# MoE phase: four gather buffers for expert rows, all slot lists loaded up front, residual reloads moved later

A Trainium2 kernel in raw Bass, reviewed for correctness before it was run.

## The reference

~~~python
import numpy as np
import jax
import jax.numpy as jnp
def _softmax(x, axis=-1):
    return jax.nn.softmax(x, axis=axis)
def _gelu(x):
    return jax.nn.gelu(x, approximate=True)
def _silu(x):
    return jax.nn.silu(x)
def _sigmoid(x):
    return jax.nn.sigmoid(x)
def _layernorm(x, axis=-1, eps=1e-05):
    m = jnp.mean(x, axis=axis, keepdims=True)
    v = jnp.var(x, axis=axis, keepdims=True)
    return (x - m) / jnp.sqrt(v + eps)
def _scatter_add(tgt, idx, src, axis=0):
    return tgt.at[idx].add(src)
def _segment_sum(src, seg, n):
    return jax.ops.segment_sum(src, seg, n)
kernel_name = 'mk_recurrent_d1_jaxref_r8_9f6400'
def setup_inputs(seed: int=0):
    np.random.seed(seed)
    _w = jnp.asarray
    def _L0_attn_setup():
        import jax, jax.numpy as jnp
        import numpy as np
        E = 256
        H = 16
        HD = E // H
        CKV = 64
        CQ = 192
        RD = 64
        SCALE = 1.0 / np.sqrt(HD + RD)
        def _rope(qr, kr, offset=0):
            s = qr.shape[2]
            t = jnp.arange(offset, offset + s, dtype=jnp.float32)
            inv_freq = 1.0 / 10000.0 ** (jnp.arange(0, RD, 2, dtype=jnp.float32) / RD)
            freqs = t[:, None] * inv_freq[None, :]
            cos = jnp.concatenate([jnp.cos(freqs)] * 2, axis=-1)
            sin = jnp.concatenate([jnp.sin(freqs)] * 2, axis=-1)
            def rot(x):
                x1, x2 = (x[..., :RD // 2], x[..., RD // 2:])
                return jnp.concatenate([-x2, x1], axis=-1)
            return (qr * cos + rot(qr) * sin, kr * cos + rot(kr) * sin)
        key = jax.random.key(seed)
        ks = jax.random.split(key, 10)
        def w(k, out_d, in_d):
            return jax.random.normal(k, (out_d, in_d), jnp.float32) * (1.0 / np.sqrt(in_d))
        return {'x': jax.random.normal(ks[0], (2, 256, E), jnp.float32), 'w_dq': w(ks[1], CQ, E), 'w_uq': w(ks[2], H * HD, CQ), 'w_dkv': w(ks[3], CKV, E), 'w_uk': w(ks[4], H * HD, CKV), 'w_uv': w(ks[5], H * HD, CKV), 'w_qr': w(ks[6], H * RD, CQ), 'w_kr': w(ks[7], H * RD, E), 'w_out': w(ks[8], E, E)}
    _L0_attn_in = _L0_attn_setup()
    def _L0_ffn_setup():
        import jax, jax.numpy as jnp
        import numpy as np
        B, S, HID = (2, 256, 256)
        NUM_HEADS = 16
        HEAD_DIM = HID // NUM_HEADS
        NUM_EXPERTS = 8
        TOP_K = 2
        INTER = 512
        EPS = 1e-05
        def _rmsnorm(x, w, eps=EPS):
            return x * jax.lax.rsqrt(jnp.mean(x * x, axis=-1, keepdims=True) + eps) * w
        def _moe(x_flat, Wr, Wg, Wu, Wd):
            T = x_flat.shape[0]
            logits = x_flat @ Wr.T
            top_logits, top_idx = jax.lax.top_k(logits, TOP_K)
            probs = jax.nn.softmax(top_logits, axis=-1)
            cw = jnp.zeros((T, NUM_EXPERTS), x_flat.dtype)
            cw = cw.at[jnp.arange(T)[:, None], top_idx].add(probs)
            hg = jnp.einsum('eih,th->eti', Wg, x_flat)
            hu = jnp.einsum('eih,th->eti', Wu, x_flat)
            y = jnp.einsum('ehi,eti->eth', Wd, jax.nn.silu(hg) * hu)
            return jnp.einsum('eth,te->th', y, cw)
        key = jax.random.key(seed)
        ks = jax.random.split(key, 12)
        sd_h = 1.0 / np.sqrt(HID)
        sd_i = 1.0 / np.sqrt(INTER)
        return {'x': jax.random.normal(ks[0], (B, S, HID), jnp.float32), 'Wq': jax.random.normal(ks[1], (HID, HID), jnp.float32) * sd_h, 'Wk': jax.random.normal(ks[2], (HID, HID), jnp.float32) * sd_h, 'Wv': jax.random.normal(ks[3], (HID, HID), jnp.float32) * sd_h, 'Wo': jax.random.normal(ks[4], (HID, HID), jnp.float32) * sd_h, 'w_ln1': jnp.ones((HID,), jnp.float32), 'w_ln2': jnp.ones((HID,), jnp.float32), 'Wr': jax.random.normal(ks[5], (NUM_EXPERTS, HID), jnp.float32) * sd_h, 'Wg': jax.random.normal(ks[6], (NUM_EXPERTS, INTER, HID), jnp.float32) * sd_h, 'Wu': jax.random.normal(ks[7], (NUM_EXPERTS, INTER, HID), jnp.float32) * sd_h, 'Wd': jax.random.normal(ks[8], (NUM_EXPERTS, HID, INTER), jnp.float32) * sd_i}
    _L0_ffn_in = _L0_ffn_setup()
    _d = {'L0_attn_x': _L0_attn_in['x'], 'L0_attn_w_dq': _L0_attn_in['w_dq'], 'L0_attn_w_uq': _L0_attn_in['w_uq'], 'L0_attn_w_dkv': _L0_attn_in['w_dkv'], 'L0_attn_w_uk': _L0_attn_in['w_uk'], 'L0_attn_w_uv': _L0_attn_in['w_uv'], 'L0_attn_w_qr': _L0_attn_in['w_qr'], 'L0_attn_w_kr': _L0_attn_in['w_kr'], 'L0_attn_w_out': _L0_attn_in['w_out'], 'L0_ffn_Wq': _L0_ffn_in['Wq'], 'L0_ffn_Wk': _L0_ffn_in['Wk'], 'L0_ffn_Wv': _L0_ffn_in['Wv'], 'L0_ffn_Wo': _L0_ffn_in['Wo'], 'L0_ffn_w_ln1': _L0_ffn_in['w_ln1'], 'L0_ffn_w_ln2': _L0_ffn_in['w_ln2'], 'L0_ffn_Wr': _L0_ffn_in['Wr'], 'L0_ffn_Wg': _L0_ffn_in['Wg'], 'L0_ffn_Wu': _L0_ffn_in['Wu'], 'L0_ffn_Wd': _L0_ffn_in['Wd']}
    _x0 = _d['L0_attn_x']
    _d['L0_attn_x'] = jax.random.normal(jax.random.fold_in(jax.random.key(seed), 1), (8, 256, 256), dtype=_x0.dtype)
    del _x0
    return _d
def reference(L0_attn_x, L0_attn_w_dq, L0_attn_w_uq, L0_attn_w_dkv, L0_attn_w_uk, L0_attn_w_uv, L0_attn_w_qr, L0_attn_w_kr, L0_attn_w_out, L0_ffn_Wq, L0_ffn_Wk, L0_ffn_Wv, L0_ffn_Wo, L0_ffn_w_ln1, L0_ffn_w_ln2, L0_ffn_Wr, L0_ffn_Wg, L0_ffn_Wu, L0_ffn_Wd):
    def _L0_attn_ref(x, w_dq, w_uq, w_dkv, w_uk, w_uv, w_qr, w_kr, w_out):
        import jax, jax.numpy as jnp
        import numpy as np
        E = 256
        H = 16
        HD = E // H
        CKV = 64
        CQ = 192
        RD = 64
        SCALE = 1.0 / np.sqrt(HD + RD)
        def _rope(qr, kr, offset=0):
            s = qr.shape[2]
            t = jnp.arange(offset, offset + s, dtype=jnp.float32)
            inv_freq = 1.0 / 10000.0 ** (jnp.arange(0, RD, 2, dtype=jnp.float32) / RD)
            freqs = t[:, None] * inv_freq[None, :]
            cos = jnp.concatenate([jnp.cos(freqs)] * 2, axis=-1)
            sin = jnp.concatenate([jnp.sin(freqs)] * 2, axis=-1)
            def rot(x):
                x1, x2 = (x[..., :RD // 2], x[..., RD // 2:])
                return jnp.concatenate([-x2, x1], axis=-1)
            return (qr * cos + rot(qr) * sin, kr * cos + rot(kr) * sin)
        b, s, _ = x.shape
        c_q = x @ w_dq.T
        q_c = (c_q @ w_uq.T).reshape(b, s, H, HD).transpose(0, 2, 1, 3)
        c_kv = x @ w_dkv.T
        k_c = (c_kv @ w_uk.T).reshape(b, s, H, HD).transpose(0, 2, 1, 3)
        v = (c_kv @ w_uv.T).reshape(b, s, H, HD).transpose(0, 2, 1, 3)
        q_r = (c_q @ w_qr.T).reshape(b, s, H, RD).transpose(0, 2, 1, 3)
        k_r = (x @ w_kr.T).reshape(b, s, H, RD).transpose(0, 2, 1, 3)
        q_r, k_r = _rope(q_r, k_r, offset=0)
        q = jnp.concatenate([q_c, q_r], axis=-1)
        k = jnp.concatenate([k_c, k_r], axis=-1)
        attn = jnp.einsum('bhqd,bhkd->bhqk', q, k) * SCALE
        mask = jnp.triu(jnp.full((s, s), -jnp.inf, jnp.float32), k=1)
        attn = jax.nn.softmax((attn + mask).astype(jnp.float32), axis=-1).astype(q.dtype)
        out = jnp.einsum('bhqk,bhkd->bhqd', attn, v)
        out = out.transpose(0, 2, 1, 3).reshape(b, s, H * HD)
        return out @ w_out.T
    def _L0_ffn_ref(x, Wq, Wk, Wv, Wo, w_ln1, w_ln2, Wr, Wg, Wu, Wd):
        import jax, jax.numpy as jnp
        import numpy as np
        B, S, HID = (2, 256, 256)
        NUM_HEADS = 16
        HEAD_DIM = HID // NUM_HEADS
        NUM_EXPERTS = 8
        TOP_K = 2
        INTER = 512
        EPS = 1e-05
        def _rmsnorm(x, w, eps=EPS):
            return x * jax.lax.rsqrt(jnp.mean(x * x, axis=-1, keepdims=True) + eps) * w
        def _moe(x_flat, Wr, Wg, Wu, Wd):
            T = x_flat.shape[0]
            logits = x_flat @ Wr.T
            top_logits, top_idx = jax.lax.top_k(logits, TOP_K)
            probs = jax.nn.softmax(top_logits, axis=-1)
            cw = jnp.zeros((T, NUM_EXPERTS), x_flat.dtype)
            cw = cw.at[jnp.arange(T)[:, None], top_idx].add(probs)
            hg = jnp.einsum('eih,th->eti', Wg, x_flat)
            hu = jnp.einsum('eih,th->eti', Wu, x_flat)
            y = jnp.einsum('ehi,eti->eth', Wd, jax.nn.silu(hg) * hu)
            return jnp.einsum('eth,te->th', y, cw)
        b, s, hid = x.shape
        residual = x
        xn = _rmsnorm(x, w_ln1)
        q = (xn @ Wq.T).reshape(b, s, NUM_HEADS, HEAD_DIM)
        k = (xn @ Wk.T).reshape(b, s, NUM_HEADS, HEAD_DIM)
        v = (xn @ Wv.T).reshape(b, s, NUM_HEADS, HEAD_DIM)
        scale = 1.0 / np.sqrt(HEAD_DIM)
        attn = jnp.einsum('bqhd,bkhd->bhqk', q, k) * scale
        causal = jnp.tril(jnp.ones((s, s), bool))
        attn = jnp.where(causal[None, None], attn, -jnp.inf)
        attn = jax.nn.softmax(attn, axis=-1)
        h = jnp.einsum('bhqk,bkhd->bqhd', attn, v).reshape(b, s, hid)
        x = residual + h @ Wo.T
        residual = x
        xn = _rmsnorm(x, w_ln2)
        moe_out = _moe(xn.reshape(-1, hid), Wr, Wg, Wu, Wd).reshape(b, s, hid)
        return residual + moe_out
    x = L0_attn_x
    xn = _layernorm(x, axis=-1)
    s = _L0_attn_ref(xn, L0_attn_w_dq, L0_attn_w_uq, L0_attn_w_dkv, L0_attn_w_uk, L0_attn_w_uv, L0_attn_w_qr, L0_attn_w_kr, L0_attn_w_out)
    g = _silu(_L0_ffn_ref(xn, L0_ffn_Wq, L0_ffn_Wk, L0_ffn_Wv, L0_ffn_Wo, L0_ffn_w_ln1, L0_ffn_w_ln2, L0_ffn_Wr, L0_ffn_Wg, L0_ffn_Wu, L0_ffn_Wd))
    x = x + s * g
    return x
_drawn_inputs = setup_inputs
def setup_inputs(seed=0):
    import zlib
    import numpy as np
    out = dict(_drawn_inputs(seed))
    spreads = {'L0_ffn_w_ln1': (1.0, 0.2), 'L0_ffn_w_ln2': (1.0, 0.2)}
    factors = {}
    for name, (base, spread) in spreads.items():
        noise = np.random.default_rng([zlib.crc32(name.encode()), seed]).standard_normal(out[name].shape)
        drawn = base * np.exp(spread * noise) if base else spread * noise
        out[name] = jnp.asarray(drawn.astype(out[name].dtype))
    for name, factor in factors.items():
        out[name] = (out[name] * factor).astype(out[name].dtype)
    return out
~~~

## The kernel before

This version passed the check below.

Parts that the change does not touch are left out, as marked.

~~~python
from contextlib import ExitStack
import numpy as np
import concourse.bass as bass
from concourse import mybir
F32 = mybir.dt.float32
F32R = mybir.dt.float32r
BF16 = mybir.dt.bfloat16
U32 = mybir.dt.uint32
ALU = mybir.AluOpType
ACT = mybir.ActivationFunctionType
AX = mybir.AxisListType
P = 128
B, S, E = 8, 256, 256
H, D, RD = 16, 16, 64
CQ, CKV = 192, 64
RT = CQ // 2
NE, FF = 8, 512
T = B * S
TT = T // P
ET = E // P
HW = RD + D
MROW = HW
G = 4
NG = H // G
PADV = 32
ST = 64
MROW2 = 3 * D
V1 = D
QC, KC, VC = 0, H * HW, 2 * H * HW
Q2C = VC + H * D
V2C = Q2C + 2 * H * D
WC = V2C + H * D
CH = G * HW
EPS = 1e-5
BIG = -1e30
BOUND = 1e30
IT = FF // P
TC = 512
NC = T // TC
WG, WU, WD = 0, ET * FF, 2 * ET * FF
WE = WD + IT * E
I32 = mybir.dt.int32
BS = 256
BT = BS // P
NSTAT = NE
NDYN = (2 * T) // BS - 1
NB = NSTAT + NDYN
REGION = T
SLOTS = NE * REGION + (NDYN + 1) * BS
YROWS = 2 * T + SLOTS
STEPS = REGION // BS - 1
C_IOTA = 0
C_BASE = C_IOTA + NE
C_IDS = C_BASE + NE
C_THR = C_IDS + 8
C_TRI = C_THR + STEPS
C_J = C_TRI + NE * NE
C_ROW = C_J + NDYN
C_ALL = C_ROW + NDYN
def wait(engine, semaphore, value):
    if not isinstance(value, int) or value > 0:
        engine.wait_ge(semaphore, value)
def build(nc, x, w_cols, w_dq, w_uqr, w_dkv, w_ukv, w_out, w_o, w_ln1, w_ln2, w_r, w_experts,
          cosines, sines, ident, mask, mask_t, seen_t, upper, route_c, slots, out):
    ctx = ExitStack()
    with ctx:
        def sb(name, shape, dt=F32, stack=ctx):
            return stack.enter_context(nc.sbuf_tensor(name, shape, dt))
        def sem(name):
            return ctx.enter_context(nc.semaphore(name))
        xn = sb("xn", [P, TT, E])
        s_dram = nc.dram_tensor("mla_branch", (T, E), F32).ap()
        s_view = s_dram.rearrange("(t p) e -> p t e", p=P)
        idf = sb("idf", [P, P])
        ln2 = sb("ln2", [P, ET])
        wr = sb("wr", [P, ET, NE])
# ... lines 77 to 81 left out
        x2n = nc.dram_tensor("x2_normalised", (T, E), F32).ap()
        slot = nc.dram_tensor("slots", (SLOTS, 4), U32).ap()
        ys = nc.dram_tensor("expert_rows", (YROWS, E), F32).ap()
# ... lines 85 to 134 left out
        qt = sb("qt", [P, H, S], F32, early)
        kt = sb("kt", [P, H, S], F32, early)
        seen = sb("seen", [P, 1, P], F32, late)
        idb = sb("idb", [P, P], BF16, late)
        maskb = sb("maskb", [P, 2, P], BF16, late)
        wo1 = sb("wo1", [P, ET, E], F32, late)
        wo2 = sb("wo2", [P, ET, E], F32, late)
        qt2 = sb("qt2", [P, H, S], F32R, late)
        kt2 = sb("kt2", [P, H // 2, S], F32R, late)
        v2 = sb("v2", [P, 2, H, PADV], F32, late)
        ex = sb("ex", [P, 2 * G, 3 * P], F32, late)
        ov = sb("ov", [P, NG, S], F32, late)
        stats = ov[:, 0, 0:TT * 6].rearrange("p (t c) -> p t c", c=6)
        rec = sb("rec", [P, 2, H], F32, late)
        otk = sb("otk", [P, 2, H, D], F32, late)
        xb2 = otk[:, :, :, :].rearrange("p t h c -> p t (h c)")
        otf = sb("otf", [P, ET, S], F32, late)
        s_b = sb("s_b", [P, 2, E], F32, late)
        yt = s_b[:, :, :]
        negm2 = sb("negm2", [P, 2, H], F32, late)
        mt = xb[0:H, 0, :]
        late.close()
        early.close()
        moe = ExitStack()
        raw = sb("raw", [P, 2, WE], F32, moe)
        weh = sb("weh", [P, 2, WE], F32R, moe)
        wel = sb("wel", [P, 2, WE], F32R, moe)
        xg = sb("xg", [P, 2, BT, E], F32, moe)
        xeh = sb("xeh", [P, 2, ET, BS], F32R, moe)
        xel = sb("xel", [P, 2, ET, BS], F32R, moe)
        sg = sb("sg", [P, 2, BS], F32, moe)
        hf = sb("hf", [P, 3, BS], F32, moe)
        hh = sb("hh", [P, 3, BS], F32R, moe)
        hl = sb("hl", [P, 3, BS], F32R, moe)
        yo = sb("yo", [P, 2, BT, E], F32, moe)
        bm = sb("bm", [P, 2, STEPS * NE + 2 * NE], F32, moe)
        bmj = sb("bmj", [P, 2, NDYN * NE + NDYN], F32, moe)
        bmap = sb("bmap", [P, 2, NDYN], I32, moe)
        mt_b = sb("slot_of", [P, NB, BT, 4], U32, moe)
        xr = sb("xr", [P, TT, E], F32, moe)
        s_tok = sb("s_tok", [P, TT, E], F32, moe)
        gl = sb("gl", [P, 2, 4, E], F32, moe)
        yl = sb("yl", [P, 2, 4, 2, E], F32, moe)
        ysum = sb("ysum", [P, 2, 4, E], F32, moe)
        moe.close()
        ps = [ctx.enter_context(nc.psum_tensor(f"ps{i}", [P, 512], F32)) for i in range(8)]
        s_lr = sem("low_rank_weights_loaded")
        s_w = sem("direct_weights_loaded")
        s_c = sem("late_weights_loaded")
        s_k = sem("constants_loaded")
        s_x = [sem("x_first_batch_loaded"), sem("x_first_half_loaded"), sem("x_second_half_loaded")]
        cast = sem("masks_cast")
        clear = sem("pads_set")
        comb = sem("weights_combined")
        combh = sem("combined_high")
# ... lines 190 to 228 left out
        sd = sem("mla_out_kept")
        sst = sem("mla_out_stored")
        p2d = sem("mha_projected")
        v2d = sem("mha_v_kept")
# ... lines 233 to 251 left out
        o2 = sem("mha_out")
        x2d = sem("ffn_residual")
        s_slot = sem("slots_cleared")
        wrd = sem("router_scaled")
        st_c = sem("stats2_taken")
        st_d = sem("stats2_joined")
        ms2 = sem("mean_squares2")
        rm2 = sem("rms2_ready")
        xb2d = sem("x2_scaled")
        x2s = sem("x2_stored")
        tr3 = sem("x2_transposed")
        ytd = sem("x2T_kept")
        lgd = sem("router_logits")
        top = sem("top2_steps")
        ohd = sem("experts_marked")
        gpd = sem("logit_gap")
        gex = sem("gate_exp")
        gst = sem("gate_steps")
        rnk = sem("ranks_counted")
        pst = sem("position_steps")
        posd = sem("slots_ready")
        msc = sem("slots_scattered")
        bmd = sem("block_steps")
        bmapd = sem("block_map_ready")
        mtd = [sem(f"slot_list_loaded_{i}") for i in range(NSTAT)]
        rawd = [sem("expert_loaded_even"), sem("expert_loaded_odd")]
        wehd = sem("expert_high")
        weld = sem("expert_low")
        xgd = [sem("rows_gathered_even"), sem("rows_gathered_odd")]
        xtr = sem("rows_transposed")
        xehd = sem("rows_high")
        xeld = sem("rows_low")
        gd = sem("gate_up_done")
        sgd = sem("silu_done")
        hfd = sem("h_done")
        hhd = sem("h_high")
        hld = sem("h_low")
        dd = sem("down_done")
        yod = sem("y_kept")
        ysd = [sem("y_scattered_even"), sem("y_scattered_odd")]
        xrd = sem("x_again")
        yld = [sem(f"y_rows_loaded_{i}") for i in range(NC)]
        ysumd = sem("y_summed")
        x3d = sem("moe_added")
        gld = sem("ffn_silu")
        mud = sem("branches_multiplied")
        fin = sem("result_ready")
        s_out = sem("stored")
        last = B - 1
        N_DIRECT = 1 + ET
        N_COMB = ET * (NG + 1)
        LOADED = (slice(0, 2), slice(2, TT // 2), slice(TT // 2, TT))
        def normalised(t):
            return nc.vector.tensor_scalar(xn[:, t, :], xn[:, t, :], mv[:, t, 0:1], rstd[:, t:t + 1],
                                           ALU.subtract, ALU.mult)
        def bank2(u):
# ... lines 308 to 312 left out
        def _(sp):
# ... lines 314 to 319 left out
            for dst, src in ((w_cols_raw[:, :, :], w_cols.rearrange("(m p) n -> p m n", p=P)),
                             (ln1[:, :], w_ln1)):
                sp.dma_start(dst, src).then_inc(s_w, 16)
            sp.dma_start(slot, slots).then_inc(s_slot, 16)
            for dst, src in ((ln2[:, :], w_ln2),
                             (wr[:, :, :], w_r.rearrange("(m p) n -> p m n", p=P)),
# ... lines 326 to 337 left out
            def store_s(b):
                sp.wait_ge(sd, b + 1)
                sp.dma_start(s_view[:, bass.ds(2 * b, 2), :], s_b[:, :, :]).then_inc(sst, 16)
            def store_x2(r):
                sp.wait_ge(xb2d, r + 1)
                sp.dma_start(x2n.rearrange("(t p) e -> p t e", p=P)[:, bass.ds(2 * r, 2), :], xb2).then_inc(x2s, 16)
            row1(0)
            row2(0)
            store_s(0)
            with sp.Fori(1, last) as b:
                row1(b)
                store_x2(b - 1)
                row2(b)
                store_s(b)
            row1(last)
            store_x2(last - 1)
            row2(last)
            def load(blk, expert):
                s = blk % 2
                sp.dma_start(raw[:, s, :], expert).then_inc(rawd[s], 16)
            def load_slots(blk, rows):
                sp.dma_start(mt_b[:, blk, :, :], rows.rearrange("(j p) f -> p j f", p=P)).then_inc(mtd[blk % NSTAT], 16)
            sp.wait_ge(p2d, 3 * B)
            sp.wait_ge(v1d, 2 * B)
            load(0, w_experts[0, :, :])
            load(1, w_experts[1, :, :])
            store_s(last)
            store_x2(last)
            sp.wait_ge(x2s, 16 * B)
            sp.wait_ge(msc, 64 * B)
            for e in range(NSTAT):
                load_slots(e, slot[e * REGION:e * REGION + BS, :])
            sp.wait_ge(x2d, B)
            sp.wait_ge(sst, 16 * B)
            sp.dma_start(xr[:, :, :], x.rearrange("(t p) e -> p t e", p=P)).then_inc(xrd, 16)
            sp.dma_start(s_tok[:, :, :], s_view).then_inc(xrd, 16)
            for blk in range(2, NB):
                sp.wait_ge(weld, 4 * (blk - 1))
                if blk < NSTAT:
                    load(blk, w_experts[blk, :, :])
                else:
                    j = blk - NSTAT
                    if j == 0:
                        sp.wait_ge(bmapd, 1)
                    e = sp.value_load(bmap[0:1, 0, j:j + 1], min_val=0, max_val=NE - 1)
                    row = sp.value_load(bmap[0:1, 1, j:j + 1], min_val=0, max_val=SLOTS - BS)
                    load(blk, w_experts[bass.ds(e, 1), :, :].rearrange("o p n -> (o p) n"))
                    load_slots(blk, slot[bass.ds(row, BS), :])
            sp.wait_ge(ysd[0], 16 * BT * ((NB + 1) // 2))
            sp.wait_ge(ysd[1], 16 * BT * (NB // 2))
            y_v = ys[0:2 * T, :].rearrange("(t p k) e -> p t (k e)", p=P, k=2)
            for j in range(NC):
                if j > 1:
                    sp.wait_ge(x3d, j - 1)
                sp.dma_start(yl[:, j % 2, :, :, :].rearrange("p t k e -> p t (k e)"),
                             y_v[:, 4 * j:4 * j + 4, :]).then_inc(yld[j], 16)
            o_v = out.rearrange("(t p) e -> p t e", p=P)
            for j in range(NC):
                sp.wait_ge(fin, j + 1)
                sp.dma_start(o_v[:, 4 * j:4 * j + 4, :], xr[:, 4 * j:4 * j + 4, :]).then_inc(s_out, 16)
            sp.wait_ge(s_out, 16 * NC)
        @block.gpsimd
        def _(pool):
            nc.gpsimd.memset(mhalf[:, :], -0.5)
            nc.gpsimd.memset(oneb[:, :], 1.0)
            nc.gpsimd.memset(meta[:, :, :, :].rearrange("p t k f -> p (t k f)").bitcast(F32), 0.0)
            nc.gpsimd.memset(tok[:, :, :, RD:P], 0.0)
            nc.gpsimd.memset(v1[:, :, :, :], 0.0)
            nc.gpsimd.memset(v2[:, :, :, :], 0.0)
            nc.gpsimd.memset(ks[:, :, :, :].bitcast(F32), 0.0)
            nc.gpsimd.memset(qs[:, :, :, :].bitcast(F32), 0.0).then_inc(clear, 1)
            pool.wait_ge(clear, 1)
            nc.gpsimd.memset(v1[:, :, :, V1:V1 + 1], 1.0)
            nc.gpsimd.memset(v2[:, :, :, V1:V1 + 1], 1.0)
            nc.gpsimd.memset(tok[:, 1:4:2, :, MROW:MROW + 1], 1.0)
            nc.gpsimd.memset(ks[:, :, :, MROW2:MROW2 + 1].bitcast(F32), 1.0)
            nc.gpsimd.memset(qt2[:, :, :].bitcast(F32), 0.0).then_inc(clear, 1)
            def power(k, t):
                pool.wait_ge(st_b, t.stop + k + 1)
                nc.gpsimd.tensor_tensor(rstd[:, t], msq[:, t], mhalf[:, t], ALU.pow).then_inc(powd, 1)
            power(0, slice(0, 2))
            pool.wait_ge(wfh, 1)
            nc.gpsimd.tensor_tensor(rope_part(wl, 0), w_cols_raw[:, 0, 0:H * RD].rearrange("p (h c) -> p h c", h=H),
                                    rope_part(wh, 0).bitcast(F32), ALU.subtract).then_inc(wdonep, 1)
            power(1, slice(2, TT))
            def rope_sums(b):
                for n in range(2 * 2 * NG):
                    wait(pool, roped, 16 * b + n + 1)
                    t = tok[:, n % 4, :, 0:RD]
                    nc.gpsimd.tensor_tensor(t, t, swp[:, n % 2, :, :], ALU.add).then_inc(tokd, 1)
            rope_sums(0)
            pool.wait_ge(msd, 3)
            nc.gpsimd.tensor_tensor(rms1[:, :], msq[:, :], mhalf[:, :], ALU.pow).then_inc(rmd, 1)
            def power2(r):
                pool.wait_ge(ms2, 2 * r + 2)
                nc.gpsimd.tensor_tensor(rstd2[:, :], msq2[:, :], mhalf[:, 0:2], ALU.pow).then_inc(rm2, 1)
            def scatter_slots(r):
                pool.wait_ge(posd, r + 1)
                pool.nop(nofuse=True)
                for t in range(2):
                    for k in range(2):
                        nc.gpsimd.indirect_dma_start(slot[:, :], bass.IndirectOffsetOnAxis(posu[:, t, k:k + 1], 0),
                                                     meta[:, t, k, :], None).then_inc(msc, 16)
            rope_sums(1)
            pool.wait_ge(s_slot, 16)
            with pool.Fori(1, last) as b:
                power2(b - 1)
                rope_sums(b + 1)
                scatter_slots(b - 1)
            power2(last - 1)
            scatter_slots(last - 1)
            power2(last)
            scatter_slots(last)
            def gather(blk):
                pool.wait_ge(mtd[blk % NSTAT], 16 * (blk // NSTAT + 1))
                if blk >= 2:
                    pool.wait_ge(xtr, blk - 1)
                else:
                    pool.wait_ge(x2s, 16 * B)
                for j in range(BT):
                    nc.gpsimd.indirect_dma_start(xg[:, blk % 2, j, :], None, x2n[:, :],
                                                 bass.IndirectOffsetOnAxis(mt_b[:, blk, j, 0:1], 0)
                                                 ).then_inc(xgd[blk % 2], 16)
            def scatter(blk):
                pool.wait_ge(yod, blk + 1)
                for j in range(BT):
                    nc.gpsimd.indirect_dma_start(ys[:, :], bass.IndirectOffsetOnAxis(mt_b[:, blk, j, 1:2], 0),
                                                 yo[:, blk % 2, j, :], None).then_inc(ysd[blk % 2], 16)
            gather(0)
            gather(1)
            for blk in range(NB):
                if blk + 2 < NB:
                    gather(blk + 2)
                scatter(blk)
            for j in range(NC):
                pool.wait_ge(yld[j], 16)
                if j > 1:
                    pool.wait_ge(x3d, j - 1)
                nc.gpsimd.tensor_tensor(ysum[:, j % 2, :, :], yl[:, j % 2, :, 0, :], yl[:, j % 2, :, 1, :],
                                        ALU.add).then_inc(ysumd, 1)
        def order(step_proj, step_tr, after):
            for i in range(2 * 9 + 2):
                if i < 18:
                    step_proj(i)
                if i >= 2 and (i - 2) % 9 != 8:
                    step_tr(i - 2, 8 * ((i - 2) // 9) + (i - 2) % 9)
                after.get(i, lambda: None)()
        @block.tensor
        def _(pe):
            def mm(o, a, m, start, stop, **k):
                return nc.tensor.matmul(o, a, m, start=start, stop=stop, skip_group_check=True, **k)
            def proj(o, c0, n, tt):
                t = slice(tt * P, (tt + 1) * P)
                k = 0
                for a, m in ((xth, wh), (xth, wl), (xtl, wh)):
                    for e in range(ET):
                        i = mm(o, a[:, e, t], m[:, e, c0:c0 + n], k == 0, k == 2 * 3 - 1)
                        k += 1
                return i
            def max_t(b, negm, mx, mtr):
                wait(pe, mx, 16 * b + H)
                for t in range(2):
                    i = nc.tensor.transpose(ps[2][0:H, t * P:(t + 1) * P], negm[:, t, :], idf[:, :])
                i.then_inc(mtr, 1)
            def project_heads(b, ov_, fa, on_, fb, of_, wo, od):
                def to_tokens():
                    wait(pe, ov_, NG * b + NG)
                    for tt in range(2):
                        for g in range(NG):
                            i = nc.tensor.transpose(ps[6 + tt][:, g * P:(g + 1) * P],
                                                    ov[:, g, tt * P:(tt + 1) * P], idf[:, :])
                    i.then_inc(fa, 1)
                def back():
                    wait(pe, on_, b + 1)
                    for e in range(ET):
                        for tt in range(2):
                            a = otk[:, tt, :, :].rearrange("p h c -> p (h c)")[:, e * P:(e + 1) * P]
                            i = nc.tensor.transpose(ps[6][:, (2 * e + tt) * P:(2 * e + tt + 1) * P], a, idf[:, :])
                    i.then_inc(fb, 1)
                def project():
# ... lines 518 to 528 left out
            def transpose_x(b):
                wait(pe, t2e, 8 * b)
                wait(pe, xbd, b + 1)
                for e in range(ET):
                    for tt in range(2):
                        i = nc.tensor.transpose(ps[0][:, (2 * e + tt) * P:(2 * e + tt + 1) * P],
                                                xb[:, tt, e * P:(e + 1) * P], idf[:, :])
                i.then_inc(tr0, 1)
            def stage_p1(b, after):
                wait(pe, v2d, b)
                wait(pe, xtld, b + 1)
                def step_proj(i):
# ... lines 541 to 543 left out
                    if i >= 2:
                        j = i - 2
                        if j % 9 == 8:
                            wait(pe, v1d, 2 * b + j // 9 + 1)
                        else:
                            wait(pe, roped, 16 * b + 8 * (j // 9) + j % 9 + 1)
                    if c < 8:
                        c0 = (QC, KC)[c % 2] + (c // 2) * CH
                        proj(ps[i % 2][:, 0:CH], c0, CH, tt).then_inc(p1d, 1)
                    else:
                        proj(ps[i % 2][:, 0:H * D], VC, H * D, tt).then_inc(p1d, 1)
                def step_tr(i, n):
# ... lines 556 to 560 left out
                    for j in range(G):
                        t = nc.tensor.transpose(ps[2 + n % 2][:, j * P:(j + 1) * P], tok[:, n % 4, j, :],
                                                idf[:, :])
                    t.then_inc(tr1, 1)
                order(step_proj, step_tr, after)
            def project_qk2(b, tt):
                if tt == 0:
                    wait(pe, roped, 16 * b + 16)
                else:
                    wait(pe, s2d, 4 * b + 2)
                proj(ps[0][:, :], Q2C, 2 * H * D, tt).then_inc(p2d, 1)
# ... lines 572 to 576 left out
            def stage_p2(b, after):
                max_t(b, negm1, mx1, mtr1)
                for u in range(8):
# ... lines 580 to 588 left out
                    for j in range(4):
                        p0 = (4 * (u // 2 % 2) + j) * P
                        i = nc.tensor.transpose(bank2(u)[:, j * P:(j + 1) * P], a[:, p0:p0 + P], idf[:, :])
                    i.then_inc(tr2, 1)
                    after.get(u, lambda: None)()
# ... lines 594 to 653 left out
            def stage_t1(b, after):
                def before_h0():
                    wait(pe, ex2, 16 * b)
                    wait(pe, md1, 16 * b + 16)
                    wait(pe, v1d, 2 * b + 2)
                return heads(b, scores1, st1, ex1, exm1, pv1, ov1, v1, before_h0, lambda: wait(pe, x2d, b), max2(b), after)
            def stage_t2(b, max_head, after):
                def before_h0():
# ... lines 662 to 668 left out
            def route_transpose(r):
                wait(pe, xb2d, r + 1)
                wait(pe, v2d, r + 2 if not (isinstance(r, int) and r == last) else B)
                for e in range(ET):
                    for t in range(2):
                        i = nc.tensor.transpose(ps[1][:, (2 * e + t) * P:(2 * e + t + 1) * P],
                                                xb2[:, t, e * P:(e + 1) * P], idf[:, :])
                i.then_inc(tr3, 1)
            def route_logits(r):
# ... lines 678 to 692 left out
            def batch(b, first, more):
# ... lines 694 to 703 left out
                if more:
# ... lines 705 to 713 left out
                    stage_t2(b, max1(b + 1), after)
                else:
                    last_values()
                    max_t(b, negm2, mx2, mtr2)
# ... lines 718 to 722 left out
            for m in range(ET):
# ... lines 724 to 727 left out
                for c in range(NG + 1):
                    if w >= 7:
                        pe.wait_ge(combl, w - 6)
                    if c < NG:
                        o = ps[1 + w % 7][:, 0:CH]
                        for a in range(2):
                            i = mm(o, w_dq_raw[0:RT, a, cols], w_uqr_raw[0:RT, a, c * CH:(c + 1) * CH], a == 0, a == 1)
                    else:
                        i = mm(ps[1 + w % 7][:, :], w_dkv_raw[:, cols], w_ukv_raw[:, :], True, True)
                    i.then_inc(comb, 1)
                    w += 1
            pe.wait_ge(clear, 2)
            pe.wait_ge(combl, N_COMB)
            pe.wait_ge(wdone, 1)
            pe.wait_ge(wdonep, 1)
            stage_p1(0, {17: lambda: project_qk2(0, 0)})
            pe.wait_ge(s_c, 16 * 4)
            pe.wait_ge(cast, 3)
            for h in range(H):
                max1(0)(h)
                next_mha(0).get(h, lambda: None)()
            batch(0, True, True)
            pe.wait_ge(wrd, 1)
            with pe.Fori(1, last) as b:
                batch(b, False, True)
            batch(last, False, False)
            def rows_transpose(blk):
                pe.wait_ge(xgd[blk % 2], 16 * BT * (blk // 2 + 1))
                if blk >= 2:
                    pe.wait_ge(xeld, blk - 1)
                for e in range(ET):
                    for j in range(BT):
                        i = nc.tensor.transpose(ps[6 + blk % 2][:, (BT * e + j) * P:(BT * e + j + 1) * P],
                                                xg[:, blk % 2, j, e * P:(e + 1) * P], idf[:, :])
                i.then_inc(xtr, 1)
            def gate_up(n):
                blk, it = n // IT, n % IT
                if it == 0:
                    pe.wait_ge(weld, 4 * blk + 3)
                    pe.wait_ge(xeld, blk + 1)
                if n >= 3:
                    pe.wait_ge(hfd, n - 2)
                s = blk % 2
                o = ps[n % 3]
                first = True
                for w0, c0 in ((WG, 0), (WU, BS)):
                    k = 0
                    for wt, xt in ((weh, xeh), (wel, xeh), (weh, xel)):
                        for m in range(ET):
                            a = wt[:, s, w0 + m * FF + it * P:w0 + m * FF + (it + 1) * P]
                            i = mm(o[:, c0:c0 + BS], a, xt[:, s, m, :], first, k == 5)
                            first = False
                            k += 1
                i.then_inc(gd, 1)
            def down(n):
                blk, it = n // IT, n % IT
                pe.wait_ge(hld, n + 1)
                if it == 0:
                    pe.wait_ge(weld, 4 * blk + 4)
                    if blk >= 2:
                        pe.wait_ge(yod, blk - 1)
                s = blk % 2
                o = ps[4 + s]
                for j in range(BT):
                    for k, (a, m) in enumerate(((hh, weh), (hh, wel), (hl, weh))):
                        i = mm(o[:, j * E:(j + 1) * E], a[:, n % 3, j * P:(j + 1) * P],
# ... lines 794 to 803 left out
            rows_transpose(0)
            for n in range(IT * NB):
                gate_up(n)
                if n >= 2:
                    down(n - 2)
                if n % IT == 1 and n // IT + 1 < NB:
                    rows_transpose(n // IT + 1)
            down(IT * NB - 2)
            down(IT * NB - 1)
        @block.scalar
        def _(act):
            def copy(o, a):
                return nc.scalar.activation(o, a, ACT.Copy)
            for dst, src in ((idf[:, :], ident), (mask_f[:, 0, :], mask), (mask_f[:, 1, :], mask_t),
                             (seen[:, 0, :], seen_t), (cos_t[:, :, :], cosines), (sin_t[:, :, :], sines),
                             (up_f[:, :], upper), (rc[:, :], route_c)):
                act.dma_start(dst, src).then_inc(s_k, 16)
            def products_high(m):
                for c in range(NG + 1):
# ... lines 823 to 825 left out
                    if c < NG:
                        copy(wh[:, m, QC + c * CH:QC + (c + 1) * CH], o[:, 0:CH]).then_inc(combh, 1)
                    else:
                        copy(wh[:, m, KC:VC].rearrange("p (h c) -> p h c", h=H)[:, :, RD:HW],
                             o[:, 0:H * D].rearrange("p (h c) -> p h c", h=H))
# ... lines 831 to 844 left out
            act.wait_ge(s_k, 16 * 8)
            copy(idb[:, :], idf[:, :]).then_inc(cast, 1)
            copy(maskb[:, :, :], mask_f[:, :, :]).then_inc(cast, 1)
            copy(upb[:, :], up_f[:, :]).then_inc(cast, 1)
# ... lines 849 to 894 left out
            def stage_p2(b, after):
                max_t1(b)
                wait(act, st2, 16 * b)
                for u in range(8):
# ... lines 899 to 901 left out
                    if u % 2 == 0:
                        h0 = 8 * (u // 2 % 2)
                        copy(qt2[0:ST, h0:h0 + 8:2, t], a[0:ST, :, :]).then_inc(t2e, 1)
                    else:
                        copy(kt2[:, 4 * (u // 2 % 2):4 * (u // 2 % 2) + 4, t], a).then_inc(t2e, 1)
                    after.get(u, lambda: None)()
# ... lines 908 to 937 left out
            def keep_yt(r):
                wait(act, tr3, r + 1)
                wait(act, sst, 16 * (r + 1))
                copy(yt.rearrange("p e t -> p (e t)"), ps[1][:, :]).then_inc(ytd, 1)
            def gate_exp(r):
                wait(act, gpd, r + 1)
                nc.scalar.activation(gexp[:, :], gap[:, :], ACT.Exp).then_inc(gex, 1)
            def batch(b, first, more):
# ... lines 946 to 954 left out
                if more:
# ... lines 956 to 960 left out
                    if not first:
                        after[3] = lambda: gate_exp(b - 1)
                else:
                    max_t2(b)
                    after = {2: lambda: gate_exp(b - 1), 4: lambda: keep_back(b, fb1, of1, o1)}
# ... lines 966 to 985 left out
            def rows_high(blk):
                act.wait_ge(xtr, blk + 1)
                if blk >= 2:
                    act.wait_ge(gd, IT * (blk - 1))
                for e in range(ET):
                    i = nc.scalar.activation(xeh[:, blk % 2, e, :], ps[6 + blk % 2][:, e * BS:(e + 1) * BS], ACT.Copy,
                                             scale=ln2[:, e:e + 1])
                i.then_inc(xehd, 1)
            def silu(n):
                act.wait_ge(gd, n + 1)
                if n >= 2:
                    act.wait_ge(hfd, n - 1)
                nc.scalar.activation(sg[:, n % 2, :], ps[n % 3][:, 0:BS], ACT.Silu).then_inc(sgd, 1)
            def h_high(n):
                act.wait_ge(hfd, n + 1)
# ... lines 1001 to 1003 left out
            def keep_y(blk):
                act.wait_ge(dd, IT * (blk + 1))
                if blk >= 2:
                    act.wait_ge(ysd[blk % 2], 16 * BT * (blk // 2))
                act.wait_ge(mtd[blk % NSTAT], 16 * (blk // NSTAT + 1))
                for j in range(BT):
                    i = nc.scalar.activation(yo[:, blk % 2, j, :], ps[4 + blk % 2][:, j * E:(j + 1) * E], ACT.Copy,
                                             scale=mt_b[:, blk, j, 2:3].bitcast(F32))
# ... lines 1012 to 1014 left out
            rows_high(0)
            for n in range(IT * NB):
                blk, it = n // IT, n % IT
                silu(n)
                if n >= 1:
                    h_high(n - 1)
                if blk + 1 < NB:
                    weights_high(blk + 1, it)
                    if it == 2:
                        rows_high(blk + 1)
                if it == 2 and blk >= 1:
                    keep_y(blk - 1)
            h_high(IT * NB - 1)
            keep_y(NB - 1)
            def ffn_silu(j):
                act.wait_ge(x3d, j + 1)
# ... lines 1031 to 1036 left out
        def _(dve):
# ... lines 1038 to 1055 left out
            def products_low(m):
                for c in range(NG + 1):
# ... lines 1058 to 1060 left out
                    if c < NG:
                        cs = slice(QC + c * CH, QC + (c + 1) * CH)
                        minus(wl[:, m, cs], o[:, 0:CH], wh[:, m, cs]).then_inc(combl, 1)
                    else:
                        kh, kl = (a[:, m, KC:VC].rearrange("p (h c) -> p h c", h=H)[:, :, RD:HW] for a in (wh, wl))
                        minus(kl, o[:, 0:H * D].rearrange("p (h c) -> p h c", h=H), kh)
                        cs = slice(VC, VC + H * D)
                        minus(wl[:, m, cs], o[:, H * D:2 * H * D], wh[:, m, cs]).then_inc(combl, 1)
            def copy_batch(b):
                wait(dve, tr0, b)
                copy(xb[:, :, :], xn[:, bass.ds(2 * b, 2), :]).then_inc(xbd, 1)
            def x_low(b):
                wait(dve, xthd, b + 1)
# ... lines 1074 to 1094 left out
            def copy_rms1(b):
                wait(dve, v2d, b)
                copy(rb[:, :], rms1[:, bass.ds(2 * b, 2)]).then_inc(rbd, 1)
            def close_heads(b, fa, rc, on_, od, keep):
                def normalise():
# ... lines 1100 to 1117 left out
            def keep_s(b):
                wait(dve, sst, 16 * b)
                copy(s_b[:, :, :].rearrange("p t e -> p (t e)"), ps[7][:, :]).then_inc(sd, 1)
            def keep_x2(b):
                a = xn[:, bass.ds(2 * b, 2), :]
                nc.vector.tensor_tensor(a, ps[7][:, :].rearrange("p (t e) -> p t e", t=2), a, ALU.add).then_inc(x2d, 1)
            def close1(b):
                return close_heads(b, fa1, rc1, on1, o1, keep_s)
# ... lines 1126 to 1192 left out
            def batch(b, first, more):
                normalise, kept = ((lambda: None),) * 2 if first else close2(b - 1)
                wait(dve, st2, 16 * b)
                odd_heads(b, 0)
# ... lines 1197 to 1234 left out
            def stats_x2(r):
                dve.wait_ge(x2d, r + 1)
                dve.nop(nofuse=True)
                for t in range(2):
                    nc.vector.bn_stats(stats2[:, t, :],
                                       xn[:, bass.ds(2 * r + t, 1), :].rearrange("p o e -> p (o e)")).then_inc(st_c, 1)
                dve.wait_ge(st_c, 2 * r + 2)
                dve.nop(nofuse=True)
# ... lines 1243 to 1344 left out
            def block_map():
# ... lines 1346 to 1376 left out
                nc.vector.tensor_reduce(before, gone, AX.X, ALU.add).then_inc(bmd, 1)
                nc.vector.tensor_scalar(bmap[0:1, 0, :], which, float(NE - 1), None, ALU.min).then_inc(bmd, 1)
                dve.wait_ge(bmd, 10)
                nc.vector.scalar_tensor_tensor(out=before, in0=before, scalar=-float(BS), in1=rc[0:1, C_ROW:C_ROW + NDYN],
                                               op0=ALU.mult, op1=ALU.add).then_inc(bmd, 1)
                dve.wait_ge(bmd, 11)
                nc.vector.scalar_tensor_tensor(out=bmap[0:1, 1, :], in0=which, scalar=float(REGION), in1=before,
                                               op0=ALU.mult, op1=ALU.add).then_inc(bmapd, 1)
            def rows_low(blk):
                dve.wait_ge(xehd, blk + 1)
# ... lines 1387 to 1402 left out
            def combine(j):
                t = slice(4 * j, 4 * j + 4)
                if j == 0:
                    dve.wait_ge(xrd, 32)
                dve.wait_ge(gld, j + 1)
                nc.vector.tensor_tensor(s_tok[:, t, :], s_tok[:, t, :], gl[:, j % 2, :, :], ALU.mult).then_inc(mud, 1)
                dve.wait_ge(mud, j + 1)
                nc.vector.tensor_tensor(xr[:, t, :], xr[:, t, :], s_tok[:, t, :], ALU.add).then_inc(fin, 1)
            normalise, kept = close2(last)
            normalise()
# ... lines 1413 to 1475 left out
def kernel(**inputs):
# ... lines 1477 to 1480 left out
    args = {k: nc.dram_tensor(f"in_{k}", v.shape, mybir.dt.from_np(v.dtype), kind="ExternalInput").ap()
            for k, v in arrays.items()}
    out = nc.dram_tensor("out_0", (T, E), F32, kind="ExternalOutput").ap()
# ... lines 1484 to 1487 left out
~~~

## The change

The expert loop should never wait for its gathered rows. `xg` grows from two to `NXG = 4` slots, so the Pool queue runs three blocks ahead of the tensor engine. The slot lists of the dynamic blocks are fetched as soon as the block map is known, rather than one by one between expert loads. The large reloads of `xr` and `s_tok` move to the end of the weight stream, where they no longer delay the first expert weights.

~~~diff
--- before.py
+++ after.py
@@ -44,8 +44,9 @@
 BT = BS // P
 NSTAT = NE
 NDYN = (2 * T) // BS - 1
 NB = NSTAT + NDYN
+NXG = 4
 REGION = T
 SLOTS = NE * REGION + (NDYN + 1) * BS
 YROWS = 2 * T + SLOTS
 STEPS = REGION // BS - 1
@@ -158,9 +159,9 @@
         moe = ExitStack()
         raw = sb("raw", [P, 2, WE], F32, moe)
         weh = sb("weh", [P, 2, WE], F32R, moe)
         wel = sb("wel", [P, 2, WE], F32R, moe)
-        xg = sb("xg", [P, 2, BT, E], F32, moe)
+        xg = sb("xg", [P, NXG, BT, E], F32, moe)
         xeh = sb("xeh", [P, 2, ET, BS], F32R, moe)
         xel = sb("xel", [P, 2, ET, BS], F32R, moe)
         sg = sb("sg", [P, 2, BS], F32, moe)
         hf = sb("hf", [P, 3, BS], F32, moe)
@@ -276,9 +277,9 @@
         mtd = [sem(f"slot_list_loaded_{i}") for i in range(NSTAT)]
         rawd = [sem("expert_loaded_even"), sem("expert_loaded_odd")]
         wehd = sem("expert_high")
         weld = sem("expert_low")
-        xgd = [sem("rows_gathered_even"), sem("rows_gathered_odd")]
+        xgd = [sem(f"rows_gathered_{i}") for i in range(NXG)]
         xtr = sem("rows_transposed")
         xehd = sem("rows_high")
         xeld = sem("rows_low")
         gd = sem("gate_up_done")
@@ -366,24 +367,26 @@
             sp.wait_ge(x2s, 16 * B)
             sp.wait_ge(msc, 64 * B)
             for e in range(NSTAT):
                 load_slots(e, slot[e * REGION:e * REGION + BS, :])
-            sp.wait_ge(x2d, B)
-            sp.wait_ge(sst, 16 * B)
-            sp.dma_start(xr[:, :, :], x.rearrange("(t p) e -> p t e", p=P)).then_inc(xrd, 16)
-            sp.dma_start(s_tok[:, :, :], s_view).then_inc(xrd, 16)
+            sp.wait_ge(bmapd, 1)
+            for j in range(NDYN):
+                row = sp.value_load(bmap[0:1, 1, j:j + 1], min_val=0, max_val=SLOTS - BS)
+                load_slots(NSTAT + j, slot[bass.ds(row, BS), :])
             for blk in range(2, NB):
                 sp.wait_ge(weld, 4 * (blk - 1))
                 if blk < NSTAT:
                     load(blk, w_experts[blk, :, :])
                 else:
                     j = blk - NSTAT
-                    if j == 0:
-                        sp.wait_ge(bmapd, 1)
                     e = sp.value_load(bmap[0:1, 0, j:j + 1], min_val=0, max_val=NE - 1)
-                    row = sp.value_load(bmap[0:1, 1, j:j + 1], min_val=0, max_val=SLOTS - BS)
                     load(blk, w_experts[bass.ds(e, 1), :, :].rearrange("o p n -> (o p) n"))
-                    load_slots(blk, slot[bass.ds(row, BS), :])
+                if blk == NB - 6:
+                    sp.wait_ge(x2d, B)
+                    sp.dma_start(xr[:, :, :], x.rearrange("(t p) e -> p t e", p=P)).then_inc(xrd, 16)
+                if blk == NB - 4:
+                    sp.wait_ge(sst, 16 * B)
+                    sp.dma_start(s_tok[:, :, :], s_view).then_inc(xrd, 16)
             sp.wait_ge(ysd[0], 16 * BT * ((NB + 1) // 2))
             sp.wait_ge(ysd[1], 16 * BT * (NB // 2))
             y_v = ys[0:2 * T, :].rearrange("(t p k) e -> p t (k e)", p=P, k=2)
             for j in range(NC):
@@ -449,26 +452,26 @@
             power2(last)
             scatter_slots(last)
             def gather(blk):
                 pool.wait_ge(mtd[blk % NSTAT], 16 * (blk // NSTAT + 1))
-                if blk >= 2:
-                    pool.wait_ge(xtr, blk - 1)
-                else:
+                if blk >= NXG:
+                    pool.wait_ge(xtr, blk - NXG + 1)
+                if blk == 0:
                     pool.wait_ge(x2s, 16 * B)
                 for j in range(BT):
-                    nc.gpsimd.indirect_dma_start(xg[:, blk % 2, j, :], None, x2n[:, :],
+                    nc.gpsimd.indirect_dma_start(xg[:, blk % NXG, j, :], None, x2n[:, :],
                                                  bass.IndirectOffsetOnAxis(mt_b[:, blk, j, 0:1], 0)
-                                                 ).then_inc(xgd[blk % 2], 16)
+                                                 ).then_inc(xgd[blk % NXG], 16)
             def scatter(blk):
                 pool.wait_ge(yod, blk + 1)
                 for j in range(BT):
                     nc.gpsimd.indirect_dma_start(ys[:, :], bass.IndirectOffsetOnAxis(mt_b[:, blk, j, 1:2], 0),
                                                  yo[:, blk % 2, j, :], None).then_inc(ysd[blk % 2], 16)
-            gather(0)
-            gather(1)
+            for blk in range(NXG - 1):
+                gather(blk)
             for blk in range(NB):
-                if blk + 2 < NB:
-                    gather(blk + 2)
+                if blk + NXG - 1 < NB:
+                    gather(blk + NXG - 1)
                 scatter(blk)
             for j in range(NC):
                 pool.wait_ge(yld[j], 16)
                 if j > 1:
@@ -751,15 +754,15 @@
             with pe.Fori(1, last) as b:
                 batch(b, False, True)
             batch(last, False, False)
             def rows_transpose(blk):
-                pe.wait_ge(xgd[blk % 2], 16 * BT * (blk // 2 + 1))
+                pe.wait_ge(xgd[blk % NXG], 16 * BT * (blk // NXG + 1))
                 if blk >= 2:
                     pe.wait_ge(xeld, blk - 1)
                 for e in range(ET):
                     for j in range(BT):
                         i = nc.tensor.transpose(ps[6 + blk % 2][:, (BT * e + j) * P:(BT * e + j + 1) * P],
-                                                xg[:, blk % 2, j, e * P:(e + 1) * P], idf[:, :])
+                                                xg[:, blk % NXG, j, e * P:(e + 1) * P], idf[:, :])
                 i.then_inc(xtr, 1)
             def gate_up(n):
                 blk, it = n // IT, n % IT
                 if it == 0:
~~~

## The check

The check is the build for the chip, then a run in the instruction-level simulator with its race detector on. The run must end, and the outputs must be finite and agree with the reference within bounds. The ways it can end:

A. it passes
B. a data race: two accesses to the same memory (SBUF, PSUM or DRAM) that nothing orders, a PSUM bank conflict among them
C. a semaphore race: a wait that different increments can meet, or an increment or clear that is not ordered with a wait and can change what the wait sees
D. deadlock or hang: instructions wait on each other for ever, whether the build finds the cycle, the simulator stops, or the run times out
E. NaN or inf turns up in an output or on the way
F. wrong values: finite, but they differ from the reference by more than the check allows
G. a read of memory that was never written or still holds another tile's data, or an access out of bounds
H. the build refuses the kernel: no space, an operand or instruction that the hardware rules do not allow, or a check of the builder such as low-precision accumulation
I. the chip stops the program with an error

## The review, before the run

**xg ring.** `gather(blk)` writes slot `blk % NXG` after `pool.wait_ge(xtr, blk - NXG + 1)`. For blk 4 that is `xtr >= 1`, so the transpose of block 0 has read slot 0. `rows_transpose(blk)` waits for `16 * BT * (blk // NXG + 1)` on `xgd[blk % NXG]`, which is 32 for block 0 and 64 for block 4. The gather of block 4 starts only after the PE passed the wait of block 0, so each `xgd` has one block in flight. Safe.

**Pool order.** Gathers 0, 1 and 2 run first, then `gather(blk + 3)` before `scatter(blk)`. The gather needs `xtr >= blk`, which never depends on the scatter behind it. The `x2s` wait stands only in gather 0, and program order covers the rest. No cycle here.

**SBUF.** `xg` goes from 4 to 8 KiB per partition. The `moe` group comes to about 170 KiB and `xn` adds 16, so it probably fits. Everything after `xg` moves 4 KiB over older attention buffers. `mt_b`, `xg` and `xr` are written after `x2s >= 16 * B` and `msc >= 64 * B`, when the attention and last routing step are finished. `bm` and `bmj` are written by DVE without the `x2s` wait, so an overlap with `xb2` is conceivable. The hidden layout cannot settle it.

**xr and s_tok.** Each keeps its own wait (`x2d`, `sst`). `combine` waits for the total `xrd >= 32`, so sharing that semaphore is harmless.

**bmapd.** SP now waits for the block map before expert 2 is loaded. It hangs only if DVE calls `block_map` after work on expert 2. The call site is not shown, but the map needs only the routing counts. Static lists and experts 0 and 1 are issued earlier.

**mtd, the place that deserves least trust.** There are eight semaphores for 23 lists: `.then_inc(mtd[blk % NSTAT], 16)`. Lists 0, 8 and 16 all increment `mtd[0]`.

Before the change, list 8 was issued after `sp.wait_ge(weld, 28)`. By then list 0 had landed and its users had passed their waits. List 16 likewise came only after `weld >= 60`. Each semaphore had one load in flight.

Now SP issues lists 0 to 7, waits for `bmapd`, then issues lists 8 to 22 with only `value_load`s between them. Nothing waits on `mtd` in between.

- `gather(8)` waits for `mtd[0] >= 32`. Lists 0 and 8 should supply it, but list 16 adds another 16 and is already in flight. Lists 0 and 16, or a mixture of partial increments, reach 32 while part of `mt_b[:, 8]` is missing.
- `gather(0)` waits for `mtd[0] >= 16`. `bmapd` comes from the routing counts, and nothing shown makes it depend on the arrival of list 0. List 8 may therefore contribute to that value too.
- `keep_y` has the same waits on ACT.
- Indices 0 to 6 have three loads and index 7 has two (7 and 15), so every `mtd` semaphore is exposed.

Issuing all lists from SP does not help. The Trainium skill, "DMA: Bandwidth & Descriptors", says that completion is not FIFO per issuing engine, and that two in-flight DMAs sharing a semaphore can satisfy a wait before the earlier one has landed. The rest of the kernel follows this rule: `s_x`, `yld` and the original static lists use separate semaphores wherever intermediate waits exist.

A detector that checks which increments can meet a wait should report `mtd`. If it instead models SP completions as ordered, the values come out right. One semaphore per list (`NB` of them) would close the hole.

**Numerics.** Arithmetic is unchanged.

Chances: A 15, B 9, C 66, D 5, E 0.5, F 1, G 1, H 2, I 0.5.

Forecast: C

## The result

The version failed with a semaphore race.

~~~text
SemaphoreRace: SP (I-144) increments semaphore 197:slot_list_loaded_0 from 16 to 32 and is not ordered after Pool (I-818)'s wait for it >= 16, which can be met by SP (I-122) (incremented it to 16) and also by this update: on hardware the wait may pass after either.
~~~

## The repair

A later version passed the same check. Against the failing version:

~~~diff
--- before.py
+++ after.py
@@ -268,19 +268,19 @@
         gpd = sem("logit_gap")
         gex = sem("gate_exp")
         gst = sem("gate_steps")
         rnk = sem("ranks_counted")
         pst = sem("position_steps")
         posd = sem("slots_ready")
         msc = sem("slots_scattered")
         bmd = sem("block_steps")
         bmapd = sem("block_map_ready")
-        mtd = [sem(f"slot_list_loaded_{i}") for i in range(NSTAT)]
+        mtd = [sem(f"slot_list_loaded_{i}") for i in range(NB)]
         rawd = [sem("expert_loaded_even"), sem("expert_loaded_odd")]
         wehd = sem("expert_high")
         weld = sem("expert_low")
         xgd = [sem(f"rows_gathered_{i}") for i in range(NXG)]
         xtr = sem("rows_transposed")
         xehd = sem("rows_high")
         xeld = sem("rows_low")
         gd = sem("gate_up_done")
         sgd = sem("silu_done")
@@ -351,19 +351,19 @@
                 row2(b)
                 store_s(b)
             row1(last)
             store_x2(last - 1)
             row2(last)
             def load(blk, expert):
                 s = blk % 2
                 sp.dma_start(raw[:, s, :], expert).then_inc(rawd[s], 16)
             def load_slots(blk, rows):
-                sp.dma_start(mt_b[:, blk, :, :], rows.rearrange("(j p) f -> p j f", p=P)).then_inc(mtd[blk % NSTAT], 16)
+                sp.dma_start(mt_b[:, blk, :, :], rows.rearrange("(j p) f -> p j f", p=P)).then_inc(mtd[blk], 16)
             sp.wait_ge(p2d, 3 * B)
             sp.wait_ge(v1d, 2 * B)
             load(0, w_experts[0, :, :])
             load(1, w_experts[1, :, :])
             store_s(last)
             store_x2(last)
             sp.wait_ge(x2s, 16 * B)
             sp.wait_ge(msc, 64 * B)
             for e in range(NSTAT):
@@ -446,19 +446,19 @@
             with pool.Fori(1, last) as b:
                 power2(b - 1)
                 rope_sums(b + 1)
                 scatter_slots(b - 1)
             power2(last - 1)
             scatter_slots(last - 1)
             power2(last)
             scatter_slots(last)
             def gather(blk):
-                pool.wait_ge(mtd[blk % NSTAT], 16 * (blk // NSTAT + 1))
+                pool.wait_ge(mtd[blk], 16)
                 if blk >= NXG:
                     pool.wait_ge(xtr, blk - NXG + 1)
                 if blk == 0:
                     pool.wait_ge(x2s, 16 * B)
                 for j in range(BT):
                     nc.gpsimd.indirect_dma_start(xg[:, blk % NXG, j, :], None, x2n[:, :],
                                                  bass.IndirectOffsetOnAxis(mt_b[:, blk, j, 0:1], 0)
                                                  ).then_inc(xgd[blk % NXG], 16)
             def scatter(blk):
@@ -1002,19 +1002,19 @@
             def h_high(n):
                 act.wait_ge(hfd, n + 1)
                 if n >= 3:
                     act.wait_ge(dd, n - 2)
                 copy(hh[:, n % 3, :], hf[:, n % 3, :]).then_inc(hhd, 1)
             def keep_y(blk):
                 act.wait_ge(dd, IT * (blk + 1))
                 if blk >= 2:
                     act.wait_ge(ysd[blk % 2], 16 * BT * (blk // 2))
-                act.wait_ge(mtd[blk % NSTAT], 16 * (blk // NSTAT + 1))
+                act.wait_ge(mtd[blk], 16)
                 for j in range(BT):
                     i = nc.scalar.activation(yo[:, blk % 2, j, :], ps[4 + blk % 2][:, j * E:(j + 1) * E], ACT.Copy,
                                              scale=mt_b[:, blk, j, 2:3].bitcast(F32))
                 i.then_inc(yod, 1)
             keep_yt(last)
             gate_exp(last)
             rows_high(0)
             for n in range(IT * NB):
                 blk, it = n // IT, n % IT
~~~

## Which parts matter

Each of these was run through the same check:

- only the part of the repair at lines 360 to 360 (from `sp.dma_start(mt_b[:, blk, :, :], rows.rearrange("(j p) f -> p j f", p=`) of the failing version: was refused by the build ("IndexError: list index out of range /   line 1487, in kernel: build(nc, out=out, **args) /   line 313, in build: @block.sync")
- only the part of the repair at lines 455 to 455 (from `pool.wait_ge(mtd[blk % NSTAT], 16 * (blk // NSTAT + 1))`) of the failing version: was refused by the build ("IndexError: list index out of range /   line 1487, in kernel: build(nc, out=out, **args) /   line 402, in build: @block.gpsimd")
- only the part of the repair at lines 1011 to 1011 (from `act.wait_ge(mtd[blk % NSTAT], 16 * (blk // NSTAT + 1))`) of the failing version: was refused by the build ("IndexError: list index out of range /   line 1487, in kernel: build(nc, out=out, **args) /   line 816, in build: @block.scalar")
- the repair without its part at lines 277 to 277 (from `mtd = [sem(f"slot_list_loaded_{i}") for i in range(NSTAT)]`) of the failing version: was refused by the build ("IndexError: list index out of range /   line 1487, in kernel: build(nc, out=out, **args) /   line 313, in build: @block.sync")
- the repair without its part at lines 455 to 455 (from `pool.wait_ge(mtd[blk % NSTAT], 16 * (blk // NSTAT + 1))`) of the failing version: deadlocked ("DeadlockException: Deadlock detected! / simulate(): machine quiescent with 17 timeline(s) still parked — deadlock: /   core 0 I-385: parked on SemWait { wait: SyncWait { sync_type: semaphore, id: 223, ant_name: Some("expert_low"), wait_mode: sem_ge_imm, wait_value: Some(36), wait_reg: None }, receive_overhead_ns: 0 }")
- the repair without its part at lines 1011 to 1011 (from `act.wait_ge(mtd[blk % NSTAT], 16 * (blk // NSTAT + 1))`) of the failing version: deadlocked ("DeadlockException: Deadlock detected! / simulate(): machine quiescent with 54 timeline(s) still parked — deadlock: /   core 0 I-415: parked on SemWait { wait: SyncWait { sync_type: semaphore, id: 223, ant_name: Some("expert_low"), wait_mode: sem_ge_imm, wait_value: Some(44), wait_reg: None }, receive_overhead_ns: 0 }")

## Why

The fault is the meeting of two things: eight semaphores for 23 slot lists, and an issue loop that no longer waits for the earlier list's users between lists sharing one.

`mtd = [sem(f"slot_list_loaded_{i}") for i in range(NSTAT)]` makes eight semaphores. NB is 8 + 15 = 23. `load_slots` ends in `.then_inc(mtd[blk % NSTAT], 16)`, so lists 0, 8 and 16 all raise `slot_list_loaded_0`.

The tool's message can be counted out. The only Pool wait for that semaphore at 16 is the one in `gather(0)`, since `16 * (blk // NSTAT + 1)` is 16 for blk 0, 32 for blk 8 and 48 for blk 16. So I-818 is that wait. I-122, which brings the semaphore to 16, is the load of list 0. I-144, which takes it from 16 to 32, is the load of list 8.

In the failing version SP issues lists 0 to 7, then `sp.wait_ge(bmapd, 1)`, then lists 8 to 22 with only `value_load`s between. The block map comes from DVE, and nothing shown makes it follow `gather(0)`'s wait. List 8 can therefore raise the semaphore before Pool has passed its wait for 16, and that wait can be met by either update.

Before the change, list 8 was issued in the expert loop after `sp.wait_ge(weld, 4 * (blk - 1))`, that is `weld >= 28`. That progress lay behind the use of the first blocks, and that version passed.

The repair has four changed lines: NB semaphores, the increment on `mtd[blk]`, and the waits in `gather` and `keep_y` for `mtd[blk]` at 16. Each semaphore now has one increment of 16 in the whole run, so no other load can meet its waits. This is a cure: the lists are still loaded early, and no wait is weakened.

The partial runs show that the lines belong together:

- Any of the three uses changed alone, or the repair without the longer list, gave an IndexError at the build, because `mtd` has only eight entries.
- Without the Pool line, `gather(8)` waits for `mtd[0]` at 32, which now stops at 16. In Pool's code that wait stands before `scatter(5)`. PE's `rows_transpose(8)` then lacks its rows, and the weight pipeline stops. The reported wait for `expert_low` at 36 equals the expert loop's `4 * (blk - 1)` on SP for block 10.
- Without the ACT line, `keep_y(8)` waits for 32 in the same way. In ACT's code it stands at step 2 of block 9, before `weights_high(10, 3)`. The reported wait for 44 fits SP's load of block 12, which needs block 10's weights finished.

These deadlocks come from mixing the old numbering with the new, and are not a second fault of the failing version. The longer list alone, and the repair without the increment line, were not run.

The `NXG` ring, the per-slot `xgd` semaphores and the later loads of `xr` and `s_tok` are untouched by the repair and passed with it.

The tool stopped at one pair. Whether it would also have named the waits for 32 and 48, those on ACT or the other seven semaphores is not shown. The same pattern holds on ACT, on the other seven semaphores, and for a wait for 32 where a third load follows; a wait for a semaphore's full total (48, or 32 on `mtd[7]`) can be met only when all of its loads have landed. Returning the dynamic list loads to the expert loop would also restore the old spacing; with the rest of the change, this is not run.

## On a chip

It can do harm on a chip: the Trainium skill's page on DMA says that two DMAs in flight on one semaphore can meet a wait with a mixture of their engines' increments while part of the earlier data is missing, and reports stale partitions from such a case. Here `gather` could then use row indices in `mt_b` that have not landed, and `scatter` and `keep_y` destination rows and gate weights. How often is not shown, since seven other list loads and the wait for `bmapd` lie between lists 0 and 8.

## The review in hindsight

The forecast was right. The deciding step was comparing what stood between two loads of one semaphore before and after: `weld >= 28` for list 8 then, only `bmapd` now. The bullet on `gather(0)` describes the very pair that the tool reported, and the proposed one semaphore per list is the repair.

One flaw is real. The review leads with `gather(8)` and says "Lists 0 and 16, or a mixture of partial increments, reach 32 while part of `mt_b[:, 8]` is missing". Both lists span 128 partitions, so both use all 16 DMA engines. Each engine's increment lands only after its earlier writes, so a complete list 16 implies that list 8's data has landed. Only the mixture does harm: some engines ahead by a list, others behind.

## What to carry to other kernels

When loads are hoisted out of a loop, list the semaphores they raise and ask for each what now separates two loads on the same one. A wait inside the old loop may have been the only thing keeping them apart. If several loads on one semaphore may be in flight and someone waits for an intermediate value, give each load its own semaphore; issuing them from one engine does not order their completions. Change the increment and every wait on every engine together, since a single old-style wait deadlocked two of the partial repairs here.
